# A change to a kernel

A Trainium2 kernel in raw Bass. Each change is traced through the code before it is run; then its result is given, and at the end why.

## The inputs

From the reference program:

~~~python
kernel_name = 'mk_hybrid_d1_jaxref_r8_16f0fa'
~~~

The reference program's inputs, by name, type and shape:

~~~text
L0_attn_a_x: float32 [8, 512, 128]
L0_attn_a_in_proj_w: float32 [512, 128]
L0_attn_a_sel_proj_w: float32 [2072, 128]
L0_attn_a_out_proj_w: float32 [128, 512]
L0_attn_a_A_log: float32 [8]
L0_attn_a_dt_bias: float32 [8]
L0_attn_a_rms_weight: float32 [512]
L0_attn_b_in_proj_w: float32 [384, 128]
L0_attn_b_in_proj_b: float32 [384]
L0_attn_b_out_proj_w: float32 [128, 128]
L0_attn_b_out_proj_b: float32 [128]
L0_ffn_weight: float32 [128, 128]
L0_ffn_alpha: float32 [1]
L0_ffn_bias: float32 [128]
~~~

## The kernel

This version passes the check below. Parts that the changes do not touch are left out, as marked.

~~~python
from contextlib import ExitStack
import numpy as np
import concourse.bass as bass
from concourse import mybir
F32 = mybir.dt.float32
ALU = mybir.AluOpType
# ... lines 7 to 12 stand in the diff
NT = NB * NC
H = 8
HH = 4
N = 128
PD = 64
D = 128
UNITS = 2 * NB
AH = 16
AD = D // AH
BIAS_F, BIAS_O = 3 * D, 7 * D
BIAS = 11 * D
BIAS_IN = 5 * D
SC = 48
COS, SIN, BAND, SW, CD = 0, 8, 16, 32, 40
EPS_LN, EPS_RMS = 1e-5, 1e-6
# ... lines 28 to 33 stand in the diff
NUSE = len(USES)
VSTEPS = ["scaled", "mean0", "xc0", "var0", "xn0", "mean1", "xc1", "var1", "xn1", "max", "sub", "sum", "rec", "onorm",
          "mean2", "xc2", "var2", "xn2"]
# ... lines 37 to 71 stand in the diff
    return len(GSTEPS) * c + GSTEPS.index(name) + 1
def x_step(name, c):
    return len(XSTEPS) * c + XSTEPS.index(name) + 1
# ... lines 75 to 81 stand in the diff
              ["abs", "a", "ez", "es", "lz", "alpha", "dec", "suf", "cd", "rows_a", "rows"] +
              [("W", g) for g in (0, 1, 2, 3, 4, 6, 7)] + ["sin", "packed"])
PA["xnT"] = PA["T", NC - 1, 1]
PV = numbered(["even"] + [n for c in range(NC + 1) for n in
# ... lines 86 to 92 stand in the diff
                            ([("scal", c - 1, 0), ("scal", c - 1, 1)] if c else [])] +
              ["phi", "cums", "rows", "shifts"] + [("W", g) for g in range(8)])
def pi_parts():
    c1 = 6.28125
    c2 = float(np.float32(np.round((TWO_PI - c1) * 2.0 ** 21) / 2.0 ** 21))
    return c1, c2, float(np.float32(TWO_PI - c1 - c2))
def hybrid_block(nc, x, in_w, sel_w, out_w, a_log, dt_bias, rms_w, qkv_w, qkv_b, ob_w, ob_b, f_w, f_alpha, f_b, out):
    ctx = ExitStack()
    with ctx:
        def sb(name, shape):
            return ctx.enter_context(nc.sbuf_tensor(name, shape, F32))
        def sem(name):
            return ctx.enter_context(nc.semaphore(name))
        def after(eng, s, count):
            if not isinstance(count, int) or count > 0:
                eng.wait_ge(s, count)
# ... lines 109 to 114 stand in the diff
        ident = sb("ident", [P, P])
        ones = sb("ones", [P, P])
        upto = sb("upto", [P, P])
        later = sb("later", [P, P])
        shift = sb("shift", [P, P])
        carry = sb("carry", [P, P])
        bandm = sb("bandm", [P, P])
# ... lines 122 to 130 stand in the diff
        bias3 = ctx.enter_context(nc.sbuf_tensor("bias3", [3, BIAS], BF16))
        ones3 = ctx.enter_context(nc.sbuf_tensor("ones3", [3, P], BF16))
        rms_c = sb("rms_c", [P, 4])
        dtb = sb("dtb", [P, H])
# ... lines 135 to 141 stand in the diff
        stats4 = sb("stats4", [P, NC, NB, 6])
        mv4 = sb("mv4", [P, NC, NB, 2])
        rstd4 = sb("rstd4", [P, NC, NB])
        rows_sb = sb("rows_sb", [P, 2, 2, P])
# ... lines 146 to 158 left out
        qkv = area[:, 0:3072].rearrange("p (s e) -> p s e", s=NB)
# ... lines 160 to 162 left out
        prod = area[:, 6144:8192].rearrange("p (k e) -> p k e", k=2)
# ... lines 164 to 170 left out
        eps_ln = sb("eps_ln", [P, NB])
        eps_rms = sb("eps_rms", [P, NB])
        rs_f = sb("rs_f", [P, NB])
        def two(name, cols):
# ... lines 175 to 184 stand in the diff
        u_nat = two("u_nat", H * PD)
        wu = two("wu", HH * PD)
        yinter = sb("yinter", [P, 2 * P])
        sdec = sb("sdec", [P, HH * PD])
# ... lines 189 to 195 stand in the diff
        bias_parts = [yT_both[0:1, 320 * k:320 * k + BIAS_IN // 2].bitcast(BF16) for k in range(3)]
        oraw = sb("oraw", [P, NB, 132])
        ps = ctx.enter_context(nc.psum_tensor("ps", [P, 8, 512], F32))
        BK_B, BK_C, BK_T, BK_G, BK_Y, BK_F0, BK_M, BK_F1 = range(8)
        BK_F = (BK_F0, BK_F1)
        ld_x = [sem(f"ld_x{c}") for c in range(NC)]
        ld_scal, ld_sel, ld_w, ld_small = sem("ld_scal"), sem("ld_sel"), sem("ld_w"), sem("ld_small")
        ld_bias, bias_in, bias_split = sem("ld_bias"), sem("bias_in"), sem("bias_split")
# ... lines 204 to 216 stand in the diff
        f_sq = sem("f_sq")
        f_pe, f_T, f_x, f_q, f_red, f_prod_v, f_prod_g, f_exp, f_v, f_g = (sem(n) for n in (
            "f_pe", "f_T", "f_x", "f_q", "f_red", "f_prod_v", "f_prod_g", "f_exp", "f_v", "f_g"))
        block = ctx.enter_context(nc.Block())
        def attention_product(eng, c, m, signal):
# ... lines 222 to 224 left out
            if m < NB:
                eng.tensor_tensor(prod[:, m % 2].rearrange("p (r e) -> p r e", r=NB),
                                  qkv[:, m, 0:D].unsqueeze(1).broadcast_to([P, NB, D]), qkv[:, :, D:2 * D],
                                  ALU.mult).then_inc(signal, 1)
            else:
                eng.wait_ge(f_exp, c + 1)
                eng.tensor_tensor(prod[:, m % 2].rearrange("p (r h d) -> p r h d", r=NB, d=AD),
                                  att_s[:, m - NB].unsqueeze(3).broadcast_to([P, NB, AH, AD]),
                                  qkv[:, :, 2 * D:3 * D].rearrange("p r (h d) -> p r h d", d=AD),
                                  ALU.mult).then_inc(signal, 1)
        def bank(k):
            return ps[:, k, :]
# ... lines 237 to 241 left out
        def _(sp):
            sp.dma_start(scal_raw, sel_w[2 * H * N + 3 * H - P:2 * H * N + 3 * H, :]).then_inc(ld_scal, 16)
            for c in range(NC):
                sp.dma_start(x_all[:, NB * c:NB * (c + 1), :], x_rows[c]).then_inc(ld_x[c], 16)
# ... lines 246 to 249 left out
            for dst, src in smalls:
                sp.dma_start(dst, src).then_inc(ld_small, 16)
            with nc.allow_non_contiguous_dma("four columns of weights"):
                sp.dma_start(rms_c[:], rms_w.rearrange("(j p) -> p j", p=P)).then_inc(ld_small, 16)
            sp.dma_start(bias_row[:, 0:3 * D], qkv_b.unsqueeze(0)).then_inc(ld_bias, 16)
            sp.dma_start(bias_row[:, 3 * D:4 * D], f_b.unsqueeze(0)).then_inc(ld_bias, 16)
            sp.dma_start(bias_row[:, 4 * D:5 * D], ob_b.unsqueeze(0)).then_inc(ld_bias, 16)
            sp.dma_start(sel_raw, sel_w[0:2 * H * N, :].rearrange("(r p) d -> p r d", p=P)).then_inc(ld_sel, 16)
# ... lines 258 to 263 stand in the diff
                for at, src in ((BIAS_F, 3 * D), (BIAS_O, 4 * D)):
                    sp.dma_start(bias3[k:k + 1, at:at + 4 * D].rearrange("o (r d) -> o r d", d=D),
                                 part[:, src:src + D].unsqueeze(1).broadcast_to([1, 4, D])).then_inc(bias_in, 16)
            sp.wait_ge(pa, PA["rows"])
            for k in range(2):
                sp.dma_start(alpha_rows[P * k:P * (k + 1), :], rows_sb[:, 0, k, :]).then_inc(rows_stored, 16)
                sp.dma_start(decay_rows[P * k:P * (k + 1), :], rows_sb[:, 1, k, :]).then_inc(rows_stored, 16)
# ... lines 271 to 284 stand in the diff
                    sp.dma_start(drow[i2][64 * k:64 * k + 64].rearrange("p (r t) -> p r t", t=P),
# ... lines 286 to 292 stand in the diff
            with sp.Fori(1, NC - 1) as c:
                for b in range(NB):
                    tile_loads(c, b)
            for b in range(NB):
                tile_loads(NC - 1, b)
        @block.gpsimd
        def _(pool):
# ... lines 300 to 315 left out
            for c in range(NC):
                pool.wait_ge(pv, PV["aggr", c])
                pool.tensor_scalar(rstd4[:, c], mv4[:, c, :, 1], 1.0, EPS_LN, ALU.mult, ALU.add).then_inc(pg, 1)
# ... lines 319 to 324 left out
            pool.tensor_tensor(bias_mid, bias_row, bias_parts[0], ALU.subtract).then_inc(bias_split, 1)
# ... lines 326 to 328 left out
            pool.tensor_tensor(bias_row, bias_mid, bias_parts[1], ALU.subtract).then_inc(bias_split, 1)
            pool.wait_ge(bias_split, 4)
            pool.tensor_copy(bias_parts[2], bias_row).then_inc(bias_split, 1)
            def add_b(c, k):
# ... lines 333 to 338 left out
                pool.tensor_tensor(bn[h][:, 1::2], bc[h][:, 1::2], bs[h][:, 0::2], ALU.add).then_inc(bn_pool, 1)
            def band_of(c, k):
                h, i2, n = k % 2, (k // 2) % 2, UNITS * c + k
                pool.wait_ge(sct_in[i2], 16 * (NB // 2 * c + k // 4 + 1))
# ... lines 343 to 345 left out
                pool.tensor_tensor(band[h].rearrange("p (h a k) -> p h a k", h=HH, k=2), mask,
                                  vals.unsqueeze(2).broadcast_to([P, HH, P // 2, 2]), ALU.mult).then_inc(band_pool, 1)
            def add_c(c, k):
# ... lines 349 to 352 left out
                pool.tensor_tensor(cn[h][:, 1::2], cc_[h][:, 1::2], cs[h][:, 0::2], ALU.add).then_inc(cn_pool, 1)
            def weigh_u(c, k):
                h, i2, n = k % 2, (k // 2) % 2, UNITS * c + k
# ... lines 356 to 358 left out
                pool.tensor_tensor(wu[h].rearrange("p (h q) -> p h q", q=PD),
                                   u_nat[i2][:, HH * PD * h:HH * PD * (h + 1)].rearrange("p (h q) -> p h q", q=PD),
                                   w, ALU.mult).then_inc(wu_pool, 1)
            def rms_root(c):
                pool.wait_ge(o_dve, NB * c + NB)
                pool.tensor_tensor(rr_f[:], oraw[:, :, D], eps_rms[:], ALU.add).then_inc(f_g, 1)
                pool.wait_ge(f_g, g_step("ms", c))
                pool.tensor_tensor(rr_f[:], rr_f[:], mhalf[:], ALU.pow).then_inc(f_g, 1)
            def ln_root(c, k):
                pool.wait_ge(f_v, v_step(f"var{k}", c))
                pool.tensor_tensor(rs_f[:], var_f[:], eps_ln[:], ALU.add).then_inc(f_g, 1)
# ... lines 370 to 376 left out
                place(pieces, f"rs{k}", lambda c, k=k: ln_root(c, k))
            for m in POOL_PRODUCTS:
                place(pieces, f"prod{m}", lambda c, m=m: product(c, m))
            def step(c, k, follow, first=False, last=False):
# ... lines 381 to 395 stand in the diff
            run_chunks(pool, step, pieces)
        @block.scalar
        def _(act):
            def evac(dst, src):
                return act.activation(dst, src, ACT.Copy)
            count = 0
            def tick(ins, name=None):
                nonlocal count
                count += 1
                ins.then_inc(pa, 1)
                if name is not None:
                    assert PA[name] == count, (name, count)
            act.wait_ge(pp, PP["scal_w"])
            tick(evac(w_scal[:], bank(0)[:, 0:P]), "scal_w")
            for c in range(NC):
                for g in range(2):
                    act.wait_ge(pp, PP["T", c, g])
# ... lines 413 to 418 left out
            act.wait_ge(pv, PV["az"])
            tick(act.activation(EZ, AZ, ACT.Exp, scale=-1.0), "ez")
            act.wait_ge(pv, PV["scal"])
            tick(act.activation(tiles(ES), scal[:, :, 8:16], ACT.Exp, scale=-1.0), "es")
            act.wait_ge(pa, PA["ez"])
            tick(act.activation(LZ, EZ, ACT.Ln, bias=1.0), "lz")
            act.wait_ge(pv, PV["nla"])
            tick(act.activation(ALPHA, NLA, ACT.Exp), "alpha")
            act.wait_ge(pp, PP["cums"])
            tick(act.activation(DEC, bank(1)[:, 0:NT * H], ACT.Exp), "dec")
            tick(act.activation(SUF, bank(2)[:, 0:NT * H], ACT.Exp), "suf")
            tick(act.activation(packed[:, :, CD:CD + H], tiles(bank(3)[:, 0:NT * H]), ACT.Exp), "cd")
            act.wait_ge(pp, PP["rows"])
            tick(evac(rows_sb[:, 0, :, 1:P], bank(6)[:, 0:2 * P].rearrange("p (k t) -> p k t", k=2)[:, :, 1:P]), "rows_a")
# ... lines 433 to 441 stand in the diff
            tick(evac(w_of[:].rearrange("p k d -> p (k d)"), bank(7)[:, 0:2 * D]), ("W", 7))
# ... lines 443 to 448 stand in the diff
                after(act, y_pe, 2 * (tile - 2) + 2)
                if has_state(c, k - 4):
                    after(act, wu_pool, 2 * (tile - 2) + 2)
                evac(u_nat[i2], bank(BK_M)).then_inc(u_act, 1)
            def b_sin(c, k):
                h, i2, n = k % 2, (k // 2) % 2, UNITS * c + k
                act.wait_ge(bc_dve, n + 1)
                act.wait_ge(sct_in[i2], 16 * (NB // 2 * c + k // 4 + 1))
                after(act, bn_pool, n - 1)
                for q in range(HH):
                    last = act.activation(bs[h][:, N * q:N * q + N], bank(BK_B)[:, N * q:N * q + N], ACT.Copy,
                                          scale=sct[i2][:, SIN + HH * h + q:SIN + HH * h + q + 1])
                last.then_inc(bs_act, 1)
            def c_turn(c, k, part):
                h, i2, n = k % 2, (k // 2) % 2, UNITS * c + k
                if part == 0:
                    act.wait_ge(c_pe, n + 1)
                    act.wait_ge(sct_in[i2], 16 * (NB // 2 * c + k // 4 + 1))
                    after(act, cn_pool, n - 1)
                for q in (2 * part, 2 * part + 1):
                    for dst, at in ((cc_, COS), (cs, SIN)):
                        last = act.activation(dst[h][:, N * q:N * q + N], bank(BK_C)[:, N * q:N * q + N], ACT.Copy,
                                              scale=sct[i2][:, at + HH * h + q:at + HH * h + q + 1])
                if part == 1:
                    last.then_inc(c_act, 1)
            def bT_out(c, k):
# ... lines 475 to 477 left out
                evac(bT[h], bank(BK_T)).then_inc(bT_act, 1)
            def cT_out(c, k):
                h, n = k % 2, UNITS * c + k
                act.wait_ge(tc_pe, n + 1)
                after(act, y_pe, n - 1)
                evac(cT[h], bank(BK_T)).then_inc(cT_act, 1)
# ... lines 484 to 490 stand in the diff
                evac(xnT_f[:, 4 * (t % 2):4 * (t % 2) + 4, :].rearrange("p j t -> p (j t)"), bank(BK_F[USES.index(("T", t)) % 2])).then_inc(f_T, 1)
            def f_qkv_out(c, s):
                act.wait_ge(f_pe, use_done(("Q", s), c))
                evac(qkv[:, s, :], bank(BK_F[USES.index(("Q", s)) % 2])[:, 0:3 * D]).then_inc(f_q, 1)
            def f_softmax_exp(c):
                act.wait_ge(f_v, v_step("sub", c))
# ... lines 497 to 503 left out
            def f_square(c, k):
                act.wait_ge(f_v, v_step(f"xc{k}", c))
                act.activation(prod[:, 1], xn.rearrange("p s d -> p (s d)"), ACT.Square).then_inc(f_sq, 1)
# ... lines 507 to 514 left out
            place(pieces, "load", f_load)
            place(pieces, "store", f_store)
            def step(c, k, follow, first=False, last=False):
                nxt = not (last and k == UNITS - 1)
                if k % 2 == 1 and nxt:
# ... lines 520 to 538 stand in the diff
            c_turn(0, 0, 1)
            run_chunks(act, step, pieces, finish)
            act.wait_ge(rows_free, 16 * NC + 16)
        @block.vector
        def _(dve):
            count = 0
            def tick(ins, name=None, wait=False):
                nonlocal count
                count += 1
                ins.then_inc(pv, 1)
                if name is not None:
                    assert PV[name] == count, (name, count)
                if wait:
                    dve.wait_ge(pv, count)
# ... lines 553 to 555 left out
            def normalise(dst, src, mean_var, root):
                for b in range(NB):
                    last = dve.tensor_scalar(dst[:, b], src[:, b], mean_var[:, b, 0:1], root[:, b:b + 1],
                                             ALU.subtract, ALU.mult)
                return last
            for c in range(NC + 1):
                if c < NC:
                    dve.wait_ge(ld_x[c], 16)
                    for b in range(NB):
                        last = dve.bn_stats(stats4[:, c, b], x_all[:, NB * c + b, :])
                    tick(last, ("bn", c), wait=True)
                    for b in range(NB):
                        last = dve.bn_aggr(mv4[:, c, b], stats4[:, c, b])
# ... lines 569 to 579 left out
            dve.wait_ge(pv, PV["scal"])
# ... lines 581 to 584 left out
            dve.wait_ge(pa, PA["lz"])
            dve.wait_ge(pv, count)
            tick(dve.tensor_tensor(DT, RZ, LZ, ALU.add), "dt", True)
            dve.wait_ge(pa, PA["a"])
# ... lines 589 to 591 left out
            W = NB * H
# ... lines 593 to 601 left out
            dve.wait_ge(pa, PA["alpha"])
# ... lines 603 to 613 left out
            tick(dve.tensor_scalar(R2, R2, -1.0, float(np.pi / 2), ALU.mult, ALU.add), "red")
            dve.wait_ge(pp, PP["shifts"])
            tick(dve.tensor_tensor(G1, GAM, bank(4)[:, 0:NT * H], ALU.add), None, True)
            dve.wait_ge(pa, PA["suf"])
# ... lines 618 to 621 left out
            for k in range(2):
                tick(dve.scalar_tensor_tensor(pairs[:, :, :, k], tiles(DIF), even[:, k:k + 1], tiles(TMP), ALU.mult, ALU.add),
                     "packed" if k == 1 else None)
            dve.wait_ge(pa, PA["cd"])
            tick(dve.tensor_scalar(fsm[:, 1:2], bank(3)[:, NT * H:NT * H + 1], 1.0 / (D * D), TERNARY, ALU.mult, ALU.mult), None, True)
            tick(dve.tensor_scalar(fsm[:, 2:3], fsm[:, 1:2], -1.0, None, ALU.mult), None, True)
# ... lines 628 to 633 stand in the diff
            dve.wait_ge(bias_split, 5)
            dve.memset(state[:, 0:NB // 2], 0.0).then_inc(rows_free, 16)
            tick(dve.memset(state[:, NB // 2:NB], 0.0), "w_out")
            def b_cos(c, k):
                h, i2, n = k % 2, (k // 2) % 2, UNITS * c + k
                dve.wait_ge(b_pe, n + 1)
                dve.wait_ge(sct_in[i2], 16 * (NB // 2 * c + k // 4 + 1))
                after(dve, bn_pool, n - 1)
# ... lines 642 to 647 stand in the diff
                dve.wait_ge(band_pool, n + 1)
                dve.tensor_tensor_scan(lmat[h], arow[i2][:, HH * P * h:HH * P * (h + 1)], band[h], 0.0,
                                       ALU.mult, ALU.add).then_inc(l_dve, 1)
            def weigh_scores(c, k):
# ... lines 652 to 656 left out
            def y_of(c, k, inter):
                h, i2, n = k % 2, (k // 2) % 2, UNITS * c + k
# ... lines 659 to 662 left out
                if inter:
                    dve.wait_ge(drow_in[i2], 32 * (NB // 2 * c + k // 4 + 1))
                    dve.tensor_tensor(yinter[:], bank(BK_Y)[:, 2 * P:4 * P], drow[i2][:, 2 * P * h:2 * P * (h + 1)],
                                      ALU.mult).then_inc(yi_dve, 1)
                    dve.wait_ge(yi_dve, n - UNITS + 2)
                    dve.tensor_tensor(dst, bank(BK_Y)[:, 0:2 * P], yinter[:], ALU.add).then_inc(y_dve, 1)
                else:
                    dve.tensor_copy(dst, bank(BK_Y)[:, 0:2 * P]).then_inc(y_dve, 1)
            def state_of(c, k):
                h, i2, n = k % 2, (k // 2) % 2, UNITS * c + k
                b = k // 2
                st = state[:, b, HH * PD * h:HH * PD * (h + 1)].rearrange("p (h q) -> p h q", q=PD)
                dec = sct[i2][:, CD + HH * h:CD + HH * h + HH].unsqueeze(2).broadcast_to([P, HH, PD])
                dve.tensor_tensor(sdec[:].rearrange("p (h q) -> p h q", q=PD), st, dec, ALU.mult).then_inc(sd_dve, 1)
                dve.wait_ge(s_pe, n + 1)
# ... lines 678 to 688 stand in the diff
            def f_x1(c):
                dve.wait_ge(f_g, len(GSTEPS) * c + GSTEPS.index("rr") + 1)
                dve.wait_ge(fx_in, 16 * c + 16)
                t = prod[:, 0].rearrange("p (s d) -> p s d", s=NB)
# ... lines 693 to 695 left out
                dve.tensor_tensor(xres, xres, t, ALU.add).then_inc(f_x, 1)
            def f_mean(c, k):
                dve.wait_ge(f_x, x_step(["x1", ("F", 1), ("O", 1)][k], c))
                dve.tensor_reduce(mean_f[:], xres, AX.X, ALU.add).then_inc(f_v, 1)
                dve.wait_ge(f_v, v_step(f"mean{k}", c))
                dve.scalar_tensor_tensor(xn, mean_f[:].unsqueeze(2).broadcast_to([P, NB, D]), -1.0 / D, xres,
                                         ALU.mult, ALU.add).then_inc(f_v, 1)
            def f_var(c, k):
                dve.wait_ge(f_sq, 3 * c + k + 1)
                dve.tensor_reduce(var_f[:], prod[:, 1].rearrange("p (s d) -> p s d", s=NB), AX.X, ALU.add).then_inc(f_v, 1)
# ... lines 706 to 709 left out
            def f_add(c, what):
                g = what[1] % 2
                dve.wait_ge(f_pe, use_done(what, c))
                rows = xres[:, 4 * g:4 * g + 4, :].rearrange("p j d -> p (j d)")
                dve.tensor_tensor(rows, bank(BK_F[USES.index(what) % 2]), rows, ALU.add).then_inc(f_x, 1)
            def f_product(c, m):
                attention_product(dve, c, m, f_prod_v)
            def f_reduce(c, m):
# ... lines 718 to 722 left out
                if m < NB:
                    dve.tensor_reduce(att[:, P * m:P * (m + 1)], prod[:, m % 2].rearrange("p (e d) -> p e d", d=AD),
                                      AX.X, ALU.add).then_inc(f_red, 1)
                else:
                    dve.tensor_reduce(xn[:, m - NB, :], prod[:, m % 2].rearrange("p (r e) -> p e r", r=NB),
                                      AX.X, ALU.add).then_inc(f_red, 1)
            def f_softmax(c):
                dve.wait_ge(f_red, 2 * NB * c + NB)
                dve.tensor_reduce(amax[:], att_s.rearrange("p s r h -> p s h r"), AX.X, ALU.max).then_inc(f_v, 1)
                dve.wait_ge(f_v, v_step("max", c))
                dve.tensor_tensor(att_s, att_s, amax[:].unsqueeze(2).broadcast_to([P, NB, NB, AH]), ALU.subtract).then_inc(f_v, 1)
            def f_norms(c):
                dve.wait_ge(f_exp, c + 1)
                dve.tensor_reduce(asum[:], att_s.rearrange("p s r h -> p s h r"), AX.X, ALU.add).then_inc(f_v, 1)
                dve.wait_ge(f_v, v_step("sum", c))
                dve.reciprocal(asum[:], asum[:]).then_inc(f_v, 1)
            def f_onorm(c):
                dve.wait_ge(f_red, 2 * NB * c + 2 * NB)
                dve.wait_ge(f_v, v_step("rec", c))
                rows = xn.rearrange("p s (h d) -> p (s h) d", d=AD)
# ... lines 743 to 758 left out
            place(pieces, "onorm", f_onorm)
            def step(c, k, follow, first=False, last=False):
                nxt = not (last and k == UNITS - 1)
                before = not (first and k == 0)
# ... lines 763 to 786 stand in the diff
        @block.tensor
        def _(pe):
            count = 0
            def tick(ins, name):
                nonlocal count
                count += 1
                ins.then_inc(pp, 1)
                assert PP[name] == count, (name, count)
            def turn(k, src, into=0):
                for q, s in enumerate(src):
                    last = pe.transpose(bank(k)[:, into + P * q:into + P * q + P], s, ident[:])
# ... lines 798 to 801 left out
            for c in range(NC + 1):
                if c < NC:
                    for g in range(2):
                        pe.wait_ge(pv, PV["xn", c])
                        after(pe, pa, PA["T", c - 1, g] if c else 0)
                        tick(turn(1 + g, [xn_pro[c % 2][:, 4 * g + q, :] for q in range(4)]), ("T", c, g))
                if c >= 1:
                    for g in range(2):
                        pe.wait_ge(pa, PA["T", c - 1, g])
                        after(pe, pv, PV["scal", c - 2, g] if c >= 2 else 0)
                        for q in range(4):
                            last = pe.matmul(bank(3 + g)[:, P * q:P * q + P], xnT[:, NB * (c - 1) + 4 * g + q, :], w_scal[:],
# ... lines 814 to 821 left out
            pe.wait_ge(pv, PV["vp"])
# ... lines 823 to 827 left out
            pe.wait_ge(pa, PA["abs"])
            tick(pe.matmul(bank(3)[:, total:total + 1], ones[:], fsm[:, 0:1], start=True, stop=True), "cums")
            pe.wait_ge(pa, PA["dec"])
            turn(6, [ALPHA[:, 0:P], ALPHA[:, P:2 * P]])
            tick(turn(6, [DEC[:, 0:P], DEC[:, P:2 * P]], 2 * P), "rows")
            pe.wait_ge(pv, PV["beta"])
            pe.matmul(bank(4)[:, col], shift[:], DEL, start=True, stop=False)
# ... lines 835 to 847 stand in the diff
            pe.wait_ge(bias_in, 144)
            pe.wait_ge(pa, PA["W", 7])
            pe.wait_ge(pv, PV["w_out"])
# ... lines 851 to 866 stand in the diff
                after(pe, cT_act, n)
                turn(BK_T, [bn[h][:, N * q:N * q + N] for q in range(HH)]).then_inc(tb_pe, 1)
            def turn_c(c, k):
                h, n = k % 2, UNITS * c + k
                pe.wait_ge(cn_pool, n + 1)
                pe.wait_ge(bT_act, n + 1)
                turn(BK_T, [cn[h][:, N * q:N * q + N] for q in range(HH)]).then_inc(tc_pe, 1)
            def scores(c, k):
# ... lines 875 to 880 left out
                for q in range(HH):
                    last = pe.matmul(bank(BK_G)[:, P * q:P * q + P], bT[h][:, P * q:P * q + P], cT[h][:, P * q:P * q + P],
                                     start=True, stop=True)
                last.then_inc(g_pe, 1)
            def outputs(c, k, inter):
                h, i2, n = k % 2, (k // 2) % 2, UNITS * c + k
# ... lines 887 to 889 left out
                after(pe, y_dve, n)
                for q in range(HH):
                    rows, at = slice(64 * (q % 2), 64 * (q % 2) + 64), P * (q // 2)
# ... lines 893 to 900 stand in the diff
                                         cT[h][:, P * q:P * q + P], start=True, stop=True)
                last.then_inc(y_pe, 1)
            def states(c, k):
                h, n = k % 2, UNITS * c + k
                pe.wait_ge(wu_pool, n + 1)
                after(pe, m_dve, n + 1)
                for q in range(HH):
                    at = 2 * P * (q // 2) + 64 * (q % 2)
                    last = pe.matmul(bank(BK_G)[:, at:at + P], bn[h][:, N * q:N * q + N],
                                     wu[h][:, 2 * PD * (q // 2):2 * PD * (q // 2) + 2 * PD], start=True, stop=True)
# ... lines 911 to 921 stand in the diff
                if m < 2:
                    return
                if what == "T":
# ... lines 925 to 931 left out
            def f_turn(c, t):
                f_free(c, ("T", t))
                pe.wait_ge(f_v, v_step(["xn0", "xn1", "onorm", "xn2"][t // 2], c))
                turn(BK_F[USES.index(("T", t)) % 2], [xn[:, 4 * (t % 2) + q, :] for q in range(4)]).then_inc(f_pe, 1)
            def f_project(c, use):
# ... lines 937 to 941 left out
                at = BIAS_O if what == "O" else BIAS_F
                pe.matmul(f_bank(use), ones3[:], bias3[:, at:at + 4 * D], start=True, stop=False)
                for q in range(4):
                    last = pe.matmul(f_bank(use)[:, P * q:P * q + P], xnT_f[:, 4 * (q4 % 2) + q, :], w, start=False, stop=(q == 3))
                last.then_inc(f_pe, 1)
# ... lines 947 to 959 left out
            def step(c, k, follow, first=False, last=False):
                nxt = not (last and k == UNITS - 1)
                before = not (first and k == 0)
                pc, pk = (c, k - 1) if k else (c - 1, UNITS - 1)
# ... lines 964 to 980 stand in the diff
            project(0, 0)
            run_chunks(pe, step, pieces, finish)
_INS = ["L0_attn_a_x", "L0_attn_a_in_proj_w", "L0_attn_a_sel_proj_w", "L0_attn_a_out_proj_w", "L0_attn_a_A_log",
# ... lines 984 to 998 left out
~~~

## The check

Each version is built for the chip and then run in the instruction-level simulator with its race detector on. The run must end, and the outputs must be finite and agree with the reference within bounds. A version can fail by a data race, a semaphore race, a deadlock, NaN or inf, wrong values, a read of memory that it has not written, or a refusal by the build. The simulator fills memory that was never written with NaN and refuses most reads of bytes that still belong to an earlier tile.

## Change 1, to the kernel above

~~~diff
--- before.py
+++ after.py
@@ -7,6 +7,7 @@
 ACT = mybir.ActivationFunctionType
 AX = mybir.AxisListType
 BF16 = mybir.dt.bfloat16
+F32R = mybir.dt.float32r
 P = 128
 NB = 8
 NC = 4
@@ -28,6 +29,7 @@
 TERNARY = 0.7
 TWO_PI = 2.0 * np.pi
 ROUND = 1.5 * 2.0 ** 23
+LEAD = 2
 POS = 3
 USES = [("T", 0), ("T", 1), ("F", 0), ("F", 1), ("T", 2), ("T", 3)] + [("Q", s) for s in range(NB)] + \
        [("T", 4), ("T", 5), ("O", 0), ("O", 1), ("T", 6), ("T", 7), ("F", 2), ("F", 3)]
@@ -37,35 +39,42 @@
 GSTEPS = ["ms", "rr", "ve0", "rs0", "ve1", "rs1", "ve2", "rs2"]
 XSTEPS = ["x1", ("F", 0), ("F", 1), ("O", 0), ("O", 1), ("F", 2), ("F", 3)]
 POOL_PRODUCTS = (1, 4, 7, 10, 13)
-PLACE = {"load": 2, "rr": 5, "x1": 6, "mean0": 6.5, "sq0": 7, "var0": 7.5, "rs0": 8, "xn0": 9, "T0": 10, "T1": 11, "xb0": 10, "F0": 11.5, "F1": 12.5,
-         "addF0": 12, "addF1": 13, "mean1": 13.5, "sq1": 14, "var1": 14.5, "rs1": 15, "xn1": 16, "T2": 17, "T3": 18, "xb1": 17,
-         "softmax": 31, "exp": 31.5, "norms": 32, "onorm": 40, "T4": 41, "T5": 41.5, "O0": 42, "O1": 42.5,
-         "addO0": 42.5, "addO1": 43, "mean2": 43.3, "sq2": 43.5, "var2": 43.8, "rs2": 44, "xn2": 44.5, "T6": 45, "T7": 45.5, "xb2": 45,
-         "F2": 46, "F3": 46.5, "addF2": 46.5, "addF3": 47, "store": 47.9}
-PLACE.update({f"qkv{s}": 18.5 + s / 2 for s in range(NB)})
-PLACE.update({f"qadd{s}": 19 + s / 2 for s in range(NB)})
-PLACE.update({f"prod{m}": 23 + 0.9 * m + (2.3 if m >= NB else 0) for m in range(2 * NB)})
-PLACE.update({f"red{m}": 23.45 + 0.9 * m + (2.3 if m >= NB else 0) for m in range(2 * NB)})
+PLACE = {"load": 6, "rr": 6, "x1": 7, "mean0": 8, "sq0": 8.5, "var0": 9, "rs0": 9.5, "xn0": 10, "T0": 11, "T1": 11.5,
+         "F0": 12.5, "F1": 13.5, "addF0": 13, "addF1": 14, "mean1": 15, "sq1": 15.5, "var1": 16, "rs1": 16.5, "xn1": 17,
+         "T2": 18, "T3": 18.5, "softmax": 33.6, "exp": 34, "norms": 34.5, "onorm": 45, "T4": 46, "T5": 46.5, "O0": 47,
+         "O1": 47.5, "addO0": 47.5, "addO1": 48, "mean2": 48.5, "sq2": 49, "var2": 49.5, "rs2": 50, "xn2": 50.5,
+         "T6": 51, "T7": 51.5, "F2": 52, "F3": 52.5, "addF2": 52.5, "addF3": 53, "store": 53.9}
+PLACE.update({f"qkv{s}": 19 + s / 2 for s in range(NB)})
+PLACE.update({f"qadd{s}": 19.5 + s / 2 for s in range(NB)})
+PLACE.update({f"prod{m}": 23.5 + 1.15 * m + (1.9 if m >= NB else 0) for m in range(2 * NB)})
+PLACE.update({f"red{m}": 24 + 1.15 * m + (1.9 if m >= NB else 0) for m in range(2 * NB)})
 def place(pieces, name, emit):
     pieces.append((PLACE[name], emit))
     pieces.sort(key=lambda piece: piece[0])
 def at_pos(pieces, pos, c):
-    if c is not None:
-        for at, emit in pieces:
-            if int(at) == pos:
-                emit(c)
+    for at, emit in pieces:
+        if int(at) == pos:
+            emit(c)
 def run_chunks(eng, step, pieces, finish=None):
     for k in range(UNITS):
         step(0, k, None, first=True)
+    for k in range(LEAD):
+        step(1, k, None)
     with eng.Fori(1, NC - 1) as c:
-        for k in range(UNITS):
-            step(c, k, c - 1)
-    for k in range(UNITS):
-        step(NC - 1, k, NC - 2, last=True)
+        for k in range(LEAD, UNITS + LEAD):
+            step(c + k // UNITS, k % UNITS, (c - 1, k))
+    for k in range(LEAD, UNITS):
+        step(NC - 1, k, (NC - 2, k), last=True)
     if finish:
         finish(NC - 1)
-    for pos in range(POS * UNITS):
+    for pos in range(POS * UNITS, POS * (UNITS + LEAD)):
+        at_pos(pieces, pos, NC - 2)
+    for pos in range(POS * LEAD, POS * (UNITS + LEAD)):
         at_pos(pieces, pos, NC - 1)
+def at_step(pieces, follow, sub):
+    if follow is not None:
+        c, k = follow
+        at_pos(pieces, POS * k + sub, c)
 def v_step(name, c):
     return len(VSTEPS) * c + VSTEPS.index(name) + 1
 def g_step(name, c):
@@ -75,7 +84,7 @@
 def use_done(use, c):
     return NUSE * c + USES.index(use) + 1
 def has_state(c, k):
-    return not (isinstance(c, int) and c == NC - 1 and k >= 0)
+    return not (isinstance(c, int) and c == NC - 1 and k >= LEAD - 1)
 def numbered(steps):
     return {name: at + 1 for at, name in enumerate(steps) if name is not None}
 PA = numbered(["scal_w"] + [("T", c, g) for c in range(NC) for g in range(2)] +
@@ -86,7 +95,7 @@
                           ([("bn", c), ("aggr", c)] if c < NC else []) + ([("xn", c - 1)] if c else [])] +
               [("scal", c, g) for c in range(NC) for g in range(2)] +
               [None, "az", None, "dt", "nla", "v", None, None, None, "vp", None, None, None, None, None, "beta"] +
-              [None] * 7 + ["red", None, None, None, None, None, "packed", None, None, None, None, "tern", "w_out"])
+              [None] * 7 + ["red", None, None, None, None, None, "packed", None, None, None, None, "tern"] + [("lo", g) for g in range(5)] + ["w_out"])
 PV["scal"] = PV["scal", NC - 1, 1]
 PP = numbered(["scal_w"] + [n for c in range(NC + 1) for n in
                             ([("T", c, 0), ("T", c, 1)] if c < NC else []) +
@@ -109,6 +118,7 @@
         x_rows = x.rearrange("b (c t) d -> c t b d", c=NC)
         out_rows = out.rearrange("b (c t) d -> c t b d", c=NC)
         alpha_rows = nc.dram_tensor("alpha_rows", [NT * H, P], F32, kind="Internal").ap()
+        xT_rows = nc.dram_tensor("xT_rows", [NT, D, P], F32, kind="Internal").ap()
         decay_rows = nc.dram_tensor("decay_rows", [NT * H, P], F32, kind="Internal").ap()
         alpha_of_tile = alpha_rows.rearrange("(j h) t -> j (h t)", h=H)
         decay_of_tile = decay_rows.rearrange("(j r k) t -> j k r t", k=2, r=4)
@@ -122,9 +132,11 @@
         even = sb("even", [P, 2])
         mhalf = sb("mhalf", [P, NB])
         zeros = sb("zeros", [P, P])
-        w_sel = sb("w_sel", [P, 2 * H * N])
+        w_sel_hi = ctx.enter_context(nc.sbuf_tensor("w_sel_hi", [P, 2 * H * N], F32R))
+        w_sel_lo = ctx.enter_context(nc.sbuf_tensor("w_sel_lo", [P, 2 * H * N], F32R))
+        w_in_hi = ctx.enter_context(nc.sbuf_tensor("w_in_hi", [P, H * PD], F32R))
+        w_in_lo = ctx.enter_context(nc.sbuf_tensor("w_in_lo", [P, H * PD], F32R))
         w_scal = sb("w_scal", [P, P])
-        w_in = sb("w_in", [P, H * PD])
         w_out = sb("w_out", [P, 4, D])
         w_qkv = sb("w_qkv", [P, 3 * D])
         w_of = sb("w_of", [P, 2, D])
@@ -135,7 +147,8 @@
         alog = sb("alog", [P, H])
         a_pos = sb("a_pos", [P, H])
         alpha_c = sb("alpha_c", [P, 1])
-        xnT = sb("xnT", [P, NT, P])
+        turned = sb("turned", [P, NT * P])
+        xnT = turned[:].rearrange("p (j t) -> p j t", t=P)
         scal = sb("scal", [P, NT, 24])
         packed = sb("packed", [P, NT, SC])
         small = sb("small", [P, 24, NT * H])
@@ -175,10 +188,13 @@
             t = sb(name, [P, 2, cols])
             return [t[:, 0], t[:, 1]]
         xt = two("xt", P)
+        xt_hi_both = ctx.enter_context(nc.sbuf_tensor("xt_hi", [P, 2, P], F32R))
+        xt_lo_both = ctx.enter_context(nc.sbuf_tensor("xt_lo", [P, 2, P], F32R))
+        xt_hi, xt_lo = [xt_hi_both[:, k] for k in range(2)], [xt_lo_both[:, k] for k in range(2)]
         sct = two("sct", SC)
         arow = two("arow", H * P)
         drow = two("drow", 4 * P)
-        bc, bs, cc_, cs = two("bc", HH * N), two("bs", HH * N), two("cc", HH * N), two("cs", HH * N)
+        bc, bs, cc_, cs = ([turned[:, 1024 * m + 512 * k:1024 * m + 512 * k + 512] for k in range(2)] for m in range(4))
         bn, cn = two("bn", HH * N), two("cn", HH * N)
         bT, cT = two("bT", HH * P), two("cT", HH * P)
         band, lmat, mmat = two("band", HH * P), two("lmat", HH * P), two("mmat", HH * P)
@@ -189,7 +205,6 @@
         yT_both = sb("yT", [P, 8 * P])
         yT = [yT_both[:, 0:4 * P], yT_both[:, 4 * P:8 * P]]
         ysq = sb("ysq", [P, 4 * P])
-        ysum = two("ysum", P)
         state = sb("state", [P, NB, H * PD])
         xn_pro = [state[:, 2 * k:2 * k + 2].rearrange("p a (b d) -> p (a b) d", d=D) for k in range(2)]
         bias_row, bias_mid = state[0:1, 4:6].rearrange("o a b -> o (a b)")[:, 0:BIAS_IN], state[0:1, 6:8].rearrange("o a b -> o (a b)")[:, 0:BIAS_IN]
@@ -204,13 +219,14 @@
         consts = sem("consts")
         pv, pg, pa, pp = sem("pro_vector"), sem("pro_gpsimd"), sem("pro_scalar"), sem("pro_tensor")
         rows_stored = sem("rows_stored")
+        xT_stored, xh_act, xl_dve = sem("xT_stored"), sem("xh_act"), sem("xl_dve")
         packed_done = sem("packed_done")
         xt_in, sct_in = [sem("xt_in0"), sem("xt_in1")], [sem("sct_in0"), sem("sct_in1")]
         arow_in, drow_in = [sem("arow_in0"), sem("arow_in1")], [sem("drow_in0"), sem("drow_in1")]
         b_pe, c_pe, u_pe, tb_pe, tc_pe, g_pe = (sem(n) for n in ("b_pe", "c_pe", "u_pe", "tb_pe", "tc_pe", "g_pe"))
         y_pe, s_pe, o_pe = sem("y_pe"), sem("s_pe"), sem("o_pe")
         bc_dve, l_dve, m_dve, yi_dve, y_dve = (sem(n) for n in ("bc_dve", "l_dve", "m_dve", "yi_dve", "y_dve"))
-        sd_dve, s_dve, ys_dve, o_dve = (sem(n) for n in ("sd_dve", "s_dve", "ys_dve", "o_dve"))
+        sd_dve, s_dve, o_dve = (sem(n) for n in ("sd_dve", "s_dve", "o_dve"))
         bs_act, c_act, bT_act, cT_act, u_act, ysq_act = (sem(n) for n in ("bs_act", "c_act", "bT_act", "cT_act", "u_act", "ysq_act"))
         band_pool, bn_pool, cn_pool, wu_pool = sem("band_pool"), sem("bn_pool"), sem("cn_pool"), sem("wu_pool")
         fx_in, rows_free = sem("fx_in"), sem("rows_free")
@@ -258,6 +274,9 @@
             for dst, src in [(in_raw, in_w.rearrange("(r p) d -> p r d", p=P)), (out_raw, out_w),
                              (qkv_raw, qkv_w.rearrange("(r p) d -> p r d", p=P)), (ob_raw, ob_w), (f_raw, f_w)]:
                 sp.dma_start(dst, src).then_inc(ld_w, 16)
+            for c in range(NC):
+                sp.wait_ge(pa, PA["T", c, 1])
+                sp.dma_start(xT_rows[NB * c:NB * (c + 1)].rearrange("j d t -> d j t"), xnT[:, NB * c:NB * (c + 1), :]).then_inc(xT_stored, 16)
             sp.wait_ge(bias_split, 5)
             for k, part in enumerate(bias_parts):
                 sp.dma_start(bias3[k:k + 1, 0:3 * D], part[:, 0:3 * D]).then_inc(bias_in, 16)
@@ -271,14 +290,17 @@
             def tile_loads(c, b):
                 i2 = b % 2
                 tile = NB * c + b
-                after(sp, c_pe, 2 * (tile - 2) + 2)
-                sp.dma_start(xt[i2], xnT[:, tile, :]).then_inc(xt_in[i2], 16)
+                after(sp, xl_dve, tile - 1)
+                sp.dma_start(xt[i2], xT_rows[tile]).then_inc(xt_in[i2], 16)
                 after(sp, l_dve, 2 * (tile - 2) + 2)
                 sp.dma_start(arow[i2], alpha_of_tile[tile].unsqueeze(0)
                              .broadcast_to([P, H * P])).then_inc(arow_in[i2], 16)
                 after(sp, y_dve, 2 * (tile - 2) + 2)
                 if not (isinstance(c, int) and c == NC - 1 and b >= 2):
                     after(sp, s_dve, 2 * (tile - 2) + 2)
+                elif b == 2:
+                    sp.wait_ge(s_dve, UNITS * (NC - 1) + LEAD - 1)
+                    sp.wait_ge(wu_pool, UNITS * (NC - 1) + LEAD)
                 sp.dma_start(sct[i2], packed[:, tile, :]).then_inc(sct_in[i2], 16)
                 rows = decay_of_tile[tile]
                 for k in range(2):
@@ -286,7 +308,7 @@
                                  rows[k].unsqueeze(0).broadcast_to([64, 4, P])).then_inc(drow_in[i2], 16)
             sp.wait_ge(pv, PV["packed"])
             sp.wait_ge(pa, PA["packed"])
-            sp.wait_ge(pa, PA["xnT"])
+            sp.wait_ge(xT_stored, 16 * NC)
             sp.wait_ge(rows_stored, 64)
             for b in range(NB):
                 tile_loads(0, b)
@@ -381,15 +403,15 @@
                 nxt = not (last and k == UNITS - 1)
                 if nxt:
                     band_of(c, k + 1)
-                at_pos(pieces, POS * k, follow)
+                at_step(pieces, follow, 0)
                 if nxt:
                     add_b(c, k + 1)
-                at_pos(pieces, POS * k + 1, follow)
+                at_step(pieces, follow, 1)
                 if nxt:
                     add_c(c, k + 1)
                 if not last:
                     weigh_u(c, k)
-                at_pos(pieces, POS * k + 2, follow)
+                at_step(pieces, follow, 2)
             band_of(0, 0)
             add_b(0, 0)
             add_c(0, 0)
@@ -433,9 +455,9 @@
             tick(evac(rows_sb[:, 1, :, :], bank(6)[:, 2 * P:4 * P].rearrange("p (k t) -> p k t", k=2)), "rows")
             for g in range(4):
                 act.wait_ge(pp, PP["W", g])
-                tick(evac(w_sel[:, 512 * g:512 * g + 512], bank(6 if g % 2 else 7)), ("W", g))
+                tick(evac(w_sel_hi[:, 512 * g:512 * g + 512], bank(6 if g % 2 else 7)), ("W", g))
             act.wait_ge(pp, PP["W", 4])
-            tick(evac(w_in[:], bank(7)), ("W", 4))
+            tick(evac(w_in_hi[:], bank(7)), ("W", 4))
             act.wait_ge(pp, PP["W", 6])
             tick(evac(w_qkv[:], bank(6)[:, 0:3 * D]), ("W", 6))
             act.wait_ge(pp, PP["W", 7])
@@ -443,6 +465,10 @@
             act.wait_ge(pv, PV["red"])
             tick(act.activation(packed[:, :, SIN:SIN + H], tiles(R1), ACT.Sin), "sin")
             tick(act.activation(packed[:, :, COS:COS + H], tiles(R2), ACT.Sin), "packed")
+            def x_high(c, b):
+                act.wait_ge(xt_in[b % 2], 16 * (NB // 2 * c + b // 2 + 1))
+                after(act, c_pe, 2 * (NB * c + b) - 2)
+                evac(xt_hi[b % 2], xt[b % 2]).then_inc(xh_act, 1)
             def u_out(c, k):
                 i2, tile = (k // 2) % 2, NB * c + k // 2
                 act.wait_ge(u_pe, tile + 1)
@@ -484,7 +510,7 @@
             def y_square(c, b):
                 tile = NB * c + b
                 act.wait_ge(y_dve, 2 * tile + 2)
-                after(act, ys_dve, tile)
+                after(act, o_pe, tile)
                 act.activation(ysq[:], yT[b % 2], ACT.Square).then_inc(ysq_act, 1)
             def f_T_out(c, t):
                 act.wait_ge(f_pe, use_done(("T", t), c))
@@ -520,19 +546,22 @@
                     u_out(c, k + 1)
                 if nxt:
                     b_sin(c, k + 1)
-                at_pos(pieces, POS * k, follow)
+                at_step(pieces, follow, 0)
                 bT_out(c, k)
                 if nxt:
                     c_turn(c, k + 1, 0)
                 cT_out(c, k)
-                at_pos(pieces, POS * k + 1, follow)
+                at_step(pieces, follow, 1)
                 if nxt:
                     c_turn(c, k + 1, 1)
+                if k % 2 == 0 and not (last and k == UNITS - 2):
+                    x_high(c, k // 2 + 1)
                 if k % 2 == 0 and not (first and k == 0):
                     y_square(c, k // 2 - 1)
-                at_pos(pieces, POS * k + 2, follow)
+                at_step(pieces, follow, 2)
             def finish(c):
                 y_square(c, NB - 1)
+            x_high(0, 0)
             u_out(0, 0)
             b_sin(0, 0)
             c_turn(0, 0, 0)
@@ -628,6 +657,10 @@
             tick(dve.tensor_scalar(f_abs, f_raw, fsm[:, 1:2], alpha_c[:, 0:1], ALU.is_gt, ALU.mult))
             tick(dve.tensor_scalar(f_lo, f_raw, fsm[:, 2:3], alpha_c[:, 0:1], ALU.is_lt, ALU.mult), None, True)
             tick(dve.tensor_tensor(f_tern, f_abs, f_lo, ALU.subtract), "tern")
+            for g in range(5):
+                dve.wait_ge(pa, PA["W", g])
+                hi, lo = (w_sel_hi[:, 512 * g:512 * g + 512], w_sel_lo[:, 512 * g:512 * g + 512]) if g < 4 else (w_in_hi[:], w_in_lo[:])
+                tick(dve.tensor_tensor(lo, bank(6 if g in (1, 3) else 7), hi.bitcast(F32), ALU.subtract), ("lo", g))
             dve.wait_ge(pp, PP["W", 5])
             for j in range(4):
                 dve.tensor_scalar(w_out[:, j], bank(5)[:, P * j:P * j + P], rms_c[:, j:j + 1], None, ALU.mult)
@@ -642,6 +675,9 @@
                 cosv = sct[i2][:, COS + HH * h:COS + HH * h + HH].unsqueeze(2).broadcast_to([P, HH, N])
                 dve.tensor_tensor(bc[h].rearrange("p (h n) -> p h n", n=N), bank(BK_B).rearrange("p (h n) -> p h n", n=N),
                                   cosv, ALU.mult).then_inc(bc_dve, 1)
+            def x_low(c, b):
+                dve.wait_ge(xh_act, NB * c + b + 1)
+                dve.tensor_tensor(xt_lo[b % 2], xt[b % 2], xt_hi[b % 2].bitcast(F32), ALU.subtract).then_inc(xl_dve, 1)
             def scan(c, k):
                 h, i2, n = k % 2, (k // 2) % 2, UNITS * c + k
                 dve.wait_ge(arow_in[i2], 16 * (NB // 2 * c + k // 4 + 1))
@@ -678,11 +714,6 @@
                 dve.wait_ge(sd_dve, n + 1)
                 own = bank(BK_G).rearrange("p (h q) -> p h q", q=N)[:, :, 0:PD]
                 dve.tensor_tensor(st, sdec[:].rearrange("p (h q) -> p h q", q=PD), own, ALU.add).then_inc(s_dve, 1)
-            def y_sum(c, b):
-                tile = NB * c + b
-                dve.wait_ge(ysq_act, tile + 1)
-                after(dve, o_pe, tile - 1)
-                dve.tensor_reduce(ysum[b % 2], ysq[:].rearrange("p (j t) -> p t j", t=P), AX.X, ALU.add).then_inc(ys_dve, 1)
             def o_out(c, b):
                 dve.wait_ge(o_pe, NB * c + b + 1)
                 dve.tensor_copy(oraw[:, b, 0:D + 1], bank(BK_M)[:, 0:D + 1]).then_inc(o_dve, 1)
@@ -763,24 +794,24 @@
                 pc, pk = (c, k - 1) if k else (c - 1, UNITS - 1)
                 if nxt:
                     b_cos(c, k + 1)
-                at_pos(pieces, POS * k, follow)
+                at_step(pieces, follow, 0)
                 if before:
                     y_of(pc, pk, not first)
-                    if (not last or k == 0):
+                    if not last:
                         state_of(pc, pk)
                 if nxt:
                     scan(c, k + 1)
-                at_pos(pieces, POS * k + 1, follow)
+                at_step(pieces, follow, 1)
                 weigh_scores(c, k)
-                if k % 2 == 0 and before:
-                    y_sum(c, k // 2 - 1)
+                if k % 2 == 0 and not (last and k == UNITS - 2):
+                    x_low(c, k // 2 + 1)
                 if k % 2 == 1 and not (first and k == 1):
                     o_out(c if k > 1 else c - 1, (k // 2 - 1) % NB)
-                at_pos(pieces, POS * k + 2, follow)
+                at_step(pieces, follow, 2)
             def finish(c):
                 y_of(c, UNITS - 1, True)
-                y_sum(c, NB - 1)
                 o_out(c, NB - 1)
+            x_low(0, 0)
             b_cos(0, 0)
             scan(0, 0)
             run_chunks(dve, step, pieces, finish)
@@ -835,13 +866,15 @@
             pe.matmul(bank(4)[:, 0:total - NB * H], carry[:], DEL[:, NB * H:total], start=False, stop=True)
             tick(pe.matmul(bank(5)[:, col], shift[:], BETA, start=True, stop=True), "shifts")
             bank_of = [7, 6, 7, 6, 7, 5, 6, 7]
-            freed = {0: None, 1: ("rows", pa), 2: (("W", 0), pa), 3: (("W", 1), pa), 4: (("W", 2), pa), 6: (("W", 3), pa), 7: (("W", 4), pa)}
+            freed = {2: ("lo", 0), 3: ("lo", 1), 4: ("lo", 2), 6: ("lo", 3), 7: ("lo", 4)}
             for g in range(8):
                 pe.wait_ge(ld_sel if g < 4 else ld_w, 16 if g < 4 else 80)
                 if g == 5:
                     pe.wait_ge(pv, PV["packed"])
-                elif freed[g]:
-                    pe.wait_ge(pa, PA[freed[g][0]])
+                elif g == 1:
+                    pe.wait_ge(pa, PA["rows"])
+                elif g:
+                    pe.wait_ge(pv, PV[freed[g]])
                 if g == 7:
                     pe.wait_ge(pv, PV["tern"])
                 tick(turn(bank_of[g], groups[g]), ("W", g))
@@ -851,16 +884,21 @@
             def project(c, k):
                 h, i2, n = k % 2, (k // 2) % 2, UNITS * c + k
                 tile = NB * c + k // 2
-                pe.wait_ge(xt_in[i2], 16 * (NB // 2 * c + k // 4 + 1))
+                pe.wait_ge(xl_dve, tile + 1)
+                def three_passes(out, hi, lo, signal):
+                    pe.matmul(out, xt_hi[i2], hi, start=True, stop=False)
+                    pe.matmul(out, xt_hi[i2], lo, start=False, stop=False)
+                    pe.matmul(out, xt_lo[i2], hi, start=False, stop=True).then_inc(signal, 1)
                 if h == 0:
                     after(pe, u_act, tile)
                     after(pe, o_dve, tile - 2)
-                    pe.matmul(bank(BK_M), xt[i2], w_in[:], start=True, stop=True).then_inc(u_pe, 1)
+                    three_passes(bank(BK_M), w_in_hi[:], w_in_lo[:], u_pe)
                 after(pe, bs_act, n)
-                pe.matmul(bank(BK_B), xt[i2], w_sel[:, HH * N * h:HH * N * (h + 1)], start=True, stop=True).then_inc(b_pe, 1)
+                at = HH * N * h
+                three_passes(bank(BK_B), w_sel_hi[:, at:at + HH * N], w_sel_lo[:, at:at + HH * N], b_pe)
                 after(pe, c_act, n)
-                pe.matmul(bank(BK_C), xt[i2], w_sel[:, H * N + HH * N * h:H * N + HH * N * (h + 1)],
-                          start=True, stop=True).then_inc(c_pe, 1)
+                at += H * N
+                three_passes(bank(BK_C), w_sel_hi[:, at:at + HH * N], w_sel_lo[:, at:at + HH * N], c_pe)
             def turn_b(c, k):
                 h, n = k % 2, UNITS * c + k
                 pe.wait_ge(bn_pool, n + 1)
@@ -893,8 +931,7 @@
                     last = pe.matmul(bank(BK_Y)[rows, at:at + P], u_nat[i2][:, PD * (HH * h + q):PD * (HH * h + q + 1)],
                                      mmat[h][:, P * q:P * q + P], start=True, stop=True)
                 if inter:
-                    if isinstance(c, int) or k < UNITS - 1:
-                        pe.wait_ge(s_dve, n - UNITS + 1)
+                    after(pe, s_dve, n - UNITS + 1)
                     for q in range(HH):
                         rows, at = slice(64 * (q % 2), 64 * (q % 2) + 64), 2 * P + P * (q // 2)
                         last = pe.matmul(bank(BK_Y)[rows, at:at + P], state[:, b, PD * (HH * h + q):PD * (HH * h + q + 1)],
@@ -911,11 +948,13 @@
                 last.then_inc(s_pe, 1)
             def project_out(c, b, more):
                 tile = NB * c + b
-                pe.wait_ge(ys_dve, tile + 1)
+                pe.wait_ge(ysq_act, tile + 1)
                 pe.wait_ge(u_act, tile + 3 if more else NT)
                 for j in range(4):
                     pe.matmul(bank(BK_M)[:, 0:D], yT[b % 2][:, P * j:P * j + P], w_out[:, j], start=(j == 0), stop=(j == 3))
-                pe.matmul(bank(BK_M)[:, D:2 * D], ysum[b % 2], ones[:], start=True, stop=True).then_inc(o_pe, 1)
+                for j in range(4):
+                    last = pe.matmul(bank(BK_M)[:, D:2 * D], ysq[:, P * j:P * j + P], ones[:], start=(j == 0), stop=(j == 3))
+                last.then_inc(o_pe, 1)
             def f_free(c, use):
                 m = USES.index(use)
                 what, q = USES[m - 2]
@@ -964,17 +1003,17 @@
                 if nxt:
                     project(c, k + 1)
                 turn_b(c, k)
-                at_pos(pieces, POS * k, follow)
+                at_step(pieces, follow, 0)
                 if before:
                     outputs(pc, pk, not first)
                 turn_c(c, k)
-                if before and (not last or k == 0):
+                if before and not last:
                     states(pc, pk)
-                at_pos(pieces, POS * k + 1, follow)
+                at_step(pieces, follow, 1)
                 if k % 2 == 1 and not (first and k == 1):
                     project_out(c if k > 1 else c - 1, (k // 2 - 1) % NB, not (last and k >= UNITS - 1))
                 scores(c, k)
-                at_pos(pieces, POS * k + 2, follow)
+                at_step(pieces, follow, 2)
             def finish(c):
                 outputs(c, UNITS - 1, True)
                 project_out(c, NB - 1, False)
~~~

### Trace

1. Hunks in order.
 - `F32R`, `LEAD = 2`, and new `PLACE` values (6 to 53.9, `xb*` keys gone).
 - `run_chunks`, `at_pos`, `at_step`; `has_state` threshold now `k >= LEAD - 1`; PV gains five `("lo", g)`.
 - DRAM `xT_rows`; `w_sel`/`w_in` split into hi/lo F32R; `turned` holds both `xnT` and `bc, bs, cc_, cs`; `xt_hi`/`xt_lo`; `ysum` removed.
 - Semaphores `xT_stored`, `xh_act`, `xl_dve` added, `ys_dve` removed.
 - SP: stores of `xnT`, new waits in `tile_loads`.
 - ACT: evacuations to hi, `x_high`, `y_square` waits `o_pe`.
 - DVE: `lo` subtracts, `x_low`, `y_sum` removed, `state_of` only if not last.
 - PE: `freed`, three-pass `project`, `s_dve` wait, `project_out` over `ysq`, `states` only if not last.

2. Schedule. Steps run (0,0..15), (1,0..1), then for c=1,2 the k=2..17, then (3,2..15). The c=2 trip ends with (3,0) and (3,1), both emitted with symbolic chunk. Follow positions are 3k+sub: 6..53 for chunks 0 and 1 in the loop; chunk 2 gets 6..47 in the tail, then 48..53; chunk 3 gets 6..53. All `PLACE` values lie in 6..53, so no piece is dropped or doubled.

3. Does state production match its consumers? `states`/`state_of` run for (pc,pk) whenever not last: through (3,0). `s_pe` and `s_dve` end at 49. `weigh_u` runs through (3,1), so `wu_pool` ends at 50. SP at b=2 of chunk 3 waits `s_dve` 48+2-1=49 and `wu_pool` 50: both reached, in step (3,1). `u_out(3,4)` has `has_state(3,0)` true and waits 2*24+2=50, reached. `u_out(3,6)` sees `has_state(3,2)` false, and no `weigh_u(3,2)` exists. Outputs (3,15) wait 63-16+1=48. All counts met.

4. Static `outputs(0,15,True)`: the `s_dve` count is 0 and `after` skips it. It reads `state[:,7]`, still zero from the memset behind `w_out`, which PE awaited. `y_of(0,15)` waits `yi_dve` 15-16+2=1, its own first increment. (1,0) waits `s_dve` 1. In the loop, (c,15) waits 16c, produced by chunk c-1. Closed.

5. Can `turned` be overwritten while `xnT` is read? The four pairs fill 4*1024=4096 columns, the size NT*P. SP waits `PA["T", c, 1]` before each store, and `sp.wait_ge(xT_stored, 16 * NC)` before any tile load; only the total of four DMAs is used, as the Trainium skill's DMA page asks for the full increment. `b_cos(0,0)` waits `b_pe` and `sct_in`, both downstream of that. `b_sin` and `c_turn` wait `sct_in` too. PE's scalar matmuls on `xnT` precede `b_pe` on PE. The DRAM read of `xT_rows` comes after the stores landed. Closed.

6. x split. `x_high` for tile t waits `xt_in` and `c_pe` 2t-2, so project of tile t-2 is finished. `x_low` waits `xh_act` t+1, inheriting both facts, so `xt_lo` needs nothing more. PE waits `xl_dve` t+1. SP reloads `xt` for t after `xl_dve` t-1, i.e. x_low(t-2). Numbers: t=0,1 skip; t=2 waits `c_pe` 2; t=31 waits 60 and comes from step (3,12); (3,14) is skipped. 32 splits for 32 tiles.

7. Could SP stall them? The xt load for T=k/2+1 sits behind the sct load for T-1, which needs `y_dve` 2T-4=k-2: done before step k. The sct load for T needs k, done in step k, and is used in step k+1. No cycle.

8. Weight split. Banks 7,6,7,6,7 for g=0..4 match ACT's and DVE's choice. DVE waits `PA["W", g]`, so the two engines do not meet in one bank. PE g=2,3,4,6,7 wait lo 0,1,2,3,4: each is the previous occupant of its bank. DVE lo 0..4 stand after `tern`; PE g=5 waits `packed`, g=7 `tern`; DVE then waits W5, which PE reaches after lo 2. No cycle. The PV list has five names exactly between `tern` and `w_out`, matching the ticks. PE later awaits `w_out`, covering every lo.

9. F32R operands: every matmul operand in `three_passes` is an F32R tensor written by ACT Copy or a DVE subtract, with the F32 views only for reads. Both sides share the dtype, output is 512 fp32, one bank. hi*hi + hi*lo + lo*hi drops only lo*lo. Flags are start once, then accumulate; the PSUM page's rule for a chain holds. A DVE lo reads one PSUM and one SBUF input, legal. The Trainium skill says little of float32r precision; the split form is numerically sound.

10. `ysq`: y_square(T) waits `o_pe` T, so project_out(T-1), now reading `ysq`, is done. y_square(T) is in step 2T+2, project_out(T-1) in step 2T+1, whose `u_act` T+2 comes from ACT step 2T+1. No cycle. In BK_M the second group's start clears bits only; columns 0:D were already complete, so their data stays. Summing four `ysq` blocks against `ones` equals the old `ysum` product.

11. Removing `y_sum` removes its `after(dve, o_pe, tile - 1)`. Is `yT` still guarded? y_of for tile t is in step 2t+1; o_out(t-2), in step 2t-1, waits `o_pe` t-1, so project_out(t-2) and, through `ysq_act`, y_square(t-2) are finished. Guarded. The new `oraw` timing: rr at 6 waits o_dve 8(c+1), emitted in step k=1; x1 at 7 consumes it, and o_out(c+1,0) writes in step 3. Ordered.

12. Follow order: prod m at 23.5+1.15m and red m at 24+1.15m alternate on DVE, red m-2 always earlier. red7 32.05, softmax 33.6, exp 34, norms 34.5, prod8 34.6, red15 43.15, onorm 45. Pairs in one position such as mean0/sq0 at 8, var2/sq2 at 49, rs2/xn2 at 50 have each waiter's producer on an engine whose earlier work does not need that waiter. Banks: O0/O1 at 47 follow T4/T5 evacuated at 46; T6 at 51 follows addO0 at 47. No cycle.

13. Space: +10 KiB weights, +2 KiB xt, -16 KiB pairs, -1 KiB ysum; it shrinks. The bodies of `scores`, `add_b` and `weigh_u` waits are partly left out; with the new `has_state` threshold, printed counts agree: states (3,0) is the last producer, and step (3,1) needs at most 49.

14. Weighing: no fault found. The riskiest access is the reuse of `turned` over `xnT`, closed by `sp.wait_ge(xT_stored, 16 * NC)`. What remains is left-out waits and float32r handling. The forecast is a pass.

Verdict before the run: it passes the check (chance of passing: 80 in 100).

### Result

The version passed the check.

## Why change 1 passed

A near version failed with a data race:

~~~text
RaceCondition: Single-core race (core 0)
WRITE(sct) without proper synchronization with prior op READ(sct) which is Pool instruction #361, but this WRITE is only synchronized with Pool instructions through #358. The current op is SDMA packets on HWDGE queue of SP (qSPDynamicHW) engines 0,1,2,3,4,5,6,7,8,9,10,11,12,13,14,15 (#166 on engine 0).
Prior Instruction I-1229 :  PL TensorTensor wait:S[s_pe]>=R[Pool_tmp_1179] out=[dt.float32@wu_set+256:[[512, 128], [1, 256]]] in=[dt.float32@u_nat_set+256:[[1024, 128], [1, 256]], dt.float32@sct_set+36:[[96, 128], [1, 4], [0, 64]]] op=AluOpType.mult  update:S[wu_pool]++1
[cut]
~~~

From that version to this one:

~~~diff
--- before.py
+++ after.py
@@ -301,4 +301,5 @@
                 elif b == 2:
                     sp.wait_ge(s_dve, UNITS * (NC - 1) + LEAD - 1)
+                    sp.wait_ge(wu_pool, UNITS * (NC - 1) + LEAD)
                 sp.dma_start(sct[i2], packed[:, tile, :]).then_inc(sct_in[i2], 16)
                 rows = decay_of_tile[tile]
~~~

The weakest place is the reload of `sct` for tile 26 (chunk 3, `b == 2`), which overwrites slot 0, still holding tile 24. With `LEAD = 2`, (3,0) and (3,1) are emitted without `last`, so `if not last: weigh_u(c, k)` runs for (3,1), unit 49. No `states(3,1)` follows to consume its result. Therefore `s_dve` 16·3+2−1 = 49 covers only `state_of(3,0)`, and its chain reaches only `wu_pool` 49. `y_dve` 50 does not include that product either. The line that closes the gap is `sp.wait_ge(wu_pool, UNITS * (NC - 1) + LEAD)`, value 50, counted by that very product.

The near version lacks just this line. Its message names a Pool TensorTensor that updates `wu_pool` and reads `sct_set+36`. That is slot 0, `SW` 32 plus 4, so an odd unit. The SP write was synchronized only through Pool #358, while the read is #361. The message does not print the unit number. The added wait for `wu_pool` 50 newly orders only unit 49, which is (3,1), beyond what `s_dve` 49 already orders, and it removed the race.

Before the change all of chunk 3 was `last`, so no `weigh_u` ran there and no such read existed. The deciding rule comes from code and message: a slot's overwrite must be ordered after every reader, including one whose result nobody uses. A run of this race on a chip: not run.

The trace in hindsight. Step 3 came closest. It computed `wu_pool` 50 and `s_dve` 49 correctly and saw that both are reached. It asked only whether the waits end, not which `sct` read each protects, so the riskiest reload was never traced. Step 7 discussed the `sct` loads through `y_dve` alone. Step 14 named "the reuse of `turned` over `xnT`" as riskiest. That access is indeed closed by `sp.wait_ge(xT_stored, 16 * NC)`, but the near run failed elsewhere.

Step 12 is too broad where it puts every product on DVE: `POOL_PRODUCTS` places products 1, 4, 7, 10 and 13 on Pool. Step 13 rests on left-out lines of `weigh_u`; the run settles its doubt about the waits and that about float32r handling, for the simulator.

To carry over. When a software pipeline is shifted so that extra units run a producer whose result nobody consumes, check that the reload of that producer's input slot is ordered after those extra reads too, for instance by a wait on the producer's own count, since here the consumer's semaphore stops one unit short.
